# A change to a kernel

A Trainium2 kernel in raw Bass. Each change is traced through the code before it is run; then its result is given, and at the end why.

## The inputs

From the reference program:

~~~python
kernel_name = 'mk_macaron_d1_jaxref_r8_9a9d88'
~~~

The reference program's inputs, by name, type and shape:

~~~text
L0_attn_X: float32 [16, 256, 256]
L0_attn_Wq: float32 [256, 512]
L0_attn_Wk: float32 [256, 256]
L0_attn_Wv: float32 [256, 256]
L0_attn_Wo: float32 [512, 256]
L0_ffn_w_norm: float32 [256]
L0_ffn_w_router: float32 [256, 32]
L0_ffn_w_gate: float32 [32, 256, 176]
L0_ffn_w_up: float32 [32, 256, 176]
L0_ffn_w_down: float32 [32, 176, 256]
L0_ffn_sw_gate: float32 [256, 704]
L0_ffn_sw_up: float32 [256, 704]
L0_ffn_sw_down: float32 [704, 256]
L0_ffn_w_shared_gate: float32 [256, 1]
~~~

## The kernel

This version passes the check below. Parts that the changes do not touch are left out, as marked.

~~~python
from contextlib import ExitStack
import numpy as np
import concourse.bass as bass
from concourse import mybir
ACT = mybir.ActivationFunctionType
ALU = mybir.AluOpType
AX = mybir.AxisListType
F32 = mybir.dt.float32
F32R = mybir.dt.float32r
BF16 = mybir.dt.bfloat16
I32 = mybir.dt.int32
U32 = mybir.dt.uint32
NT = 32
NB = 8
D = 256
E = 32
F = 176
FS = 704
ROW = 264
TRASH = 4096
WEC = 1216
WSC = 1408
class Queue:
    def __init__(self, sem, tokens):
        self.sem, self.tokens, self.items, self.count, self.seen = sem, tokens, [], 0, {}
    def wait(self, keys):
        for key in keys:
            sem, value = self.tokens[key]
            if self.seen.get(sem, 0) < value:
                self.items.append((sem, value))
                self.seen[sem] = value
    def __call__(self, build, wait=(), done=None):
        self.wait(wait)
        if done is None:
            self.items.append((build, None, 0))
        else:
            self.count += 1
            self.tokens[done] = (self.sem, self.count)
            self.items.append((build, self.sem, 1))
    def dma(self, build, wait, done, slot):
        self.wait(wait)
        slot[1] += 16
        self.tokens[done] = (slot[0], slot[1])
        self.items.append((build, slot[0], 16))
    def emit(self, engine):
        for item in self.items:
            if len(item) == 2:
                engine.wait_ge(*item)
            else:
                build, sem, step = item
# ... lines 51 to 71 stand in the diff
    sem = lambda name: top.enter_context(nc.semaphore(name))
    PE, DVE, ACTQ, POOL, SP = (Queue(sem("done_" + n), T) for n in ("pe", "dve", "act", "pool", "sp"))
    def slot(name):
# ... lines 75 to 82 stand in the diff
    NF = 2
    rows_d = [dram(f"rows{f}", [TRASH + 128, ROW]) for f in range(NF)]
    acc_d = [[dram(f"acc{f}_{i}", [TRASH + 128, D]) for i in range(2)] for f in range(NF)]
    ht_d = [dram(f"ht{f}", [NB, 128, 2 * 512]) for f in range(NF)]
    sh_d = [dram(f"sh{f}", [4096, D]) for f in range(NF)]
    x2_d = dram("x2", [4096, D])
# ... lines 89 to 95 stand in the diff
    tri = sb("tri", [128, 128], BF16)
    ones = sb("ones", [128, 128], BF16)
    cols = sb("cols", [128, 2])
    wnb = sb("wnb", [128, D])
    wrt = sb("wrt", [128, 2, 64])
    zero = sb("zero", [128, ROW])
    wsh = sb("wsh", [128, 2, WSC], F32R)
    wsl = sb("wsl", [128, 2, WSC], F32R)
    wdh = sb("wdh", [128, 6, D], F32R)
    wdl = sb("wdl", [128, 6, D], F32R)
    sg = sb("sg", [128, NT])
    hf = [sb(f"hf{i}", [128, 2, 512]) for i in range(1)]
# ... lines 108 to 119 stand in the diff
    st = sb("st", [128, 4, 6])
    mv = sb("mv", [128, 4, 2])
    a8 = sb("a8", [128, 2, 4])
    y8 = sb("y8", [128, 2, 4])
# ... lines 124 to 136 left out
    pk = sb("pk", [128, 4, 4])
    am = sb("am", [128, 16, 128], BF16)
    ohx = sb("ohx", [128, 2, 4, 4, 32], BF16)
    lst = sb("lst", [128, 2, 32])
# ... lines 141 to 146 stand in the diff
    gr = [sb(f"gr{i}", [128, ROW]) for i in range(3)]
    gh = [sb(f"gh{i}", [128, 256], F32R) for i in range(2)]
    gl = [sb(f"gl{i}", [128, 256], F32R) for i in range(2)]
    w4 = [sb(f"w4{i}", [128, 4]) for i in range(2)]
    w1 = [sb(f"w1{i}", [128, 1]) for i in range(4)]
    ea = [sb(f"ea{i}", [128, F]) for i in range(2)]
# ... lines 153 to 201 stand in the diff
    load("wsd", stage[:, 2 * WSC:], wsd, "wsd")
    for n, (dst, src) in enumerate([(ident, ident_d), (stagec[0], iota_d), (iotae, iotae_d), (stagec[1], tri_d),
                                    (cols, cols_d)]):
        load("const", dst[:, :], src, "const")
# ... lines 206 to 208 left out
    ACTQ(lambda e: e.activation(wsh[:, :, :].rearrange("p c n -> p (c n)"), stage[:, 0:2 * WSC], ACT.Copy),
         ["ws"], "wsh")
    ACTQ(lambda e: e.activation(wdh[:, :, :].rearrange("p c n -> p (c n)"), stage[:, 2 * WSC:], ACT.Copy),
# ... lines 212 to 218 left out
    DVE(lambda e: e.tensor_copy(tri[:, :], stagec[1][:, :]), [], "tri")
    DVE.wait(["tri"])
    PE.wait(["const", "wsl", "wdl", "tri"])
    POOL.wait(["const", "tri"])
    SP.wait(["tri", "zero"])
    def zero_rows(key, dst, n, cols_):
        src = zero[:, 0:cols_].unsqueeze(1).to_broadcast([128, n, cols_])
        SP.dma(lambda e: e.dma_start(dst.rearrange("(t p) d -> p t d", p=128), src), [], key, slot("z_" + key))
    def pre(f, b, src):
        i = b % 2
        X_, W_, H_, S_ = xt[i], rw[i], htf[i], sc[i]
# ... lines 230 to 236 stand in the diff
            SP.dma(lambda e: e.dma_start(X_[:, :, :], src["x"][512 * b:512 * b + 512, :].rearrange(
                "(j p) d -> p j d", p=128)), wait, k("x"), slot(f"x{i}"))
        @step(1)
        def _():
# ... lines 241 to 245 left out
            DVE(lambda e: e.tensor_scalar(a8[:, 1, :], mv[:, :, 1], 1.0 + 1e-6, 1e-11, op0=ALU.mult, op1=ALU.add),
# ... lines 247 to 259 left out
        def _():
# ... lines 261 to 279 left out
        def _():
# ... lines 281 to 289 left out
        def _():
# ... lines 291 to 306 left out
        def _():
# ... lines 308 to 323 left out
        def _():
# ... lines 325 to 354 left out
        def _():
# ... lines 356 to 378 left out
        def _():
# ... lines 380 to 388 left out
            else:
                DVE(lambda e: e.tensor_tensor(lst[:, :, :].rearrange("p a n -> p (a n)"), bank[:, 7, 0:64],
                                              lst[:, :, :].rearrange("p a n -> p (a n)"), op=ALU.add),
                    [k("lst"), ("list", f, b - 1)], k("list"))
            R["bank", 7] = [k("list")]
        return steps
    def indices(f):
        def fn():
            k = lambda name: (name, f)
            DVE(lambda e: e.tensor_scalar(ixa[:, :], lst[:, 0, :], 0.0, cols[:, 1:2], op0=ALU.is_equal, op1=ALU.mult),
                [("list", f, NB - 1)], k("ixa"))
            DVE(lambda e: e.scalar_tensor_tensor(ixb[:, :], lst[:, 1, :], 128.0, lst[:, 0, :], op0=ALU.mult,
                                                 op1=ALU.add), [], k("ixb"))
# ... lines 402 to 410 stand in the diff
                   [("ht", f, b)] + free(("hf", 0)), ("hf", f, b), slot("hf0"))
        def split(b):
            i = b % 2
            for c in range(2):
                ACTQ(lambda e, c=c: e.activation(hh[i][:, c, :], hf[0][:, c, :], ACT.Copy),
                     [("hf", f, b)] + free(("hh", i)), ("hh", f, b, c))
                DVE(lambda e, c=c: e.tensor_tensor(hl[i][:, c, :], hf[0][:, c, :], hh[i][:, c, :], op=ALU.subtract),
# ... lines 418 to 430 left out
        def up(b, p):
            def fn():
                i, s3 = p % 2, (6 * b + p) % 3
                k = lambda name: (name, f, b, p)
                S_, H3, L3 = sa[i], ah[s3], al[s3]
                ng = products(b, p, 256 * p, "gate")
                if p < 5:
                    ACTQ(lambda e: e.activation(S_[:, :], bank[:, ng, :], ACT.Silu), [k("gate")] + free(("sa", i)),
                         k("silu"))
                    R["bank", ng] = [k("silu")]
                    nu = products(b, p, 256 * p + 128, "up")
                    DVE(lambda e: e.tensor_tensor(S_[:, :], S_[:, :], bank[:, nu, :], op=ALU.mult),
                        [k("up"), k("silu")], k("a"))
                    R["bank", nu] = [k("a")]
                    ACTQ(lambda e: e.activation(H3[:, :], S_[:, :], ACT.Copy), [k("a")] + free(("ah", s3)), k("ah"))
                    DVE(lambda e: e.tensor_tensor(L3[:, :], S_[:, :], H3[:, :], op=ALU.subtract),
                        [k("ah")] + free(("ah", s3)), k("al"))
                else:
                    ACTQ(lambda e: e.activation(S_[0:64, :], bank[0:64, ng, :], ACT.Silu),
                         [k("gate")] + free(("sa", i)), k("silu"))
                    DVE(lambda e: e.tensor_tensor(S_[0:64, :], S_[0:64, :], bank[64:128, ng, :], op=ALU.mult),
                        [k("silu")], k("a"))
                    R["bank", ng] = [k("a")]
                    ACTQ(lambda e: e.activation(H3[0:64, :], S_[0:64, :], ACT.Copy), [k("a")] + free(("ah", s3)),
                         k("ah"))
                    DVE(lambda e: e.tensor_tensor(H3[64:128, :], S_[0:64, :], H3[0:64, :], op=ALU.subtract),
                        [k("ah")] + free(("ah", s3)), k("al"))
                R["sa", i] = [k("al"), k("ah")]
                if p == 5:
                    R["hh", b % 2] = [k("gate")]
            return fn
        def down(b, p):
            def fn():
                s3 = (6 * b + p) % 3
                H3, L3 = ah[s3], al[s3]
                for j in range(4):
                    o = bank[:, 3 + j // 2, 256 * (j % 2):256 * (j % 2) + 256]
                    tok = slice(128 * j, 128 * j + 128)
                    if p < 5:
                        terms = [(H3[:, tok], wdh[:, p, :]), (H3[:, tok], wdl[:, p, :]), (L3[:, tok], wdh[:, p, :])]
                    else:
                        terms = [(H3[:, tok], wdh[:, 5, :]), (H3[0:64, tok], wdl[0:64, 5, :])]
# ... lines 473 to 495 left out
        def finish(b, j, t, o):
# ... lines 497 to 502 left out
            DVE(lambda e: e.scalar_tensor_tensor(so[j][:, :], o, sg[:, t:t + 1], av[i][:, 0, :], op0=ALU.mult,
                                                 op1=ALU.add), [("down", f, b, 5, j | 1), ("avs", f, t), ("sg", f, b)]
                + free(("so", j)), ("so", f, t))
            R["av", i] = [("so", f, t)]
            SP.dma(lambda e: e.dma_start(sink[128 * t:128 * t + 128, :], so[j][:, :]), [("so", f, t)],
                   ("out", f, t), slot(f"so{j}"))
            R["so", j] = [("out", f, t)]
        def prep(b):
            def fn():
                fetch(b)
                split(b)
            return fn
# ... lines 515 to 530 stand in the diff
            def fn(e):
                i, (lo, hi) = e % 2, PART[n]
                SP.dma(lambda q: q.dma_start(wf[i][:, lo:hi], we[e][:, lo:hi]), free(("wf", i, n)), ("wf", f, e, n),
                       slot(f"wf{i}_{n}"))
# ... lines 535 to 541 stand in the diff
        def split_w(n):
            def fn(e):
                i, (lo, hi) = e % 2, PART[n]
                ACTQ(lambda q: q.activation(wh[i][:, lo:hi], wf[i][:, lo:hi], ACT.Copy),
                     [("wf", f, e, n)] + free(("wh", i, n)), ("wh", f, e, n))
                DVE(lambda q: q.tensor_tensor(wl[i][:, lo:hi], wf[i][:, lo:hi], wh[i][:, lo:hi], op=ALU.subtract),
                    [("wh", f, e, n)] + free(("wh", i, n)), ("wl", f, e, n))
                R["wf", i, n] = [("wl", f, e, n)]
            return fn
        def rows_T(e):
# ... lines 552 to 567 left out
        def gate_up(e):
# ... lines 569 to 578 left out
            ACTQ(lambda q: q.activation(ea[i][:, :], bank[:, GU, 0:F], ACT.Silu), [k("gu")] + free(("ea", i)),
                 k("es"))
            DVE(lambda q: q.tensor_tensor(ea[i][:, :], ea[i][:, :], bank[:, GU, F:2 * F], op=ALU.mult),
                [k("es")], k("ea"))
            R["bank", GU] = [k("ea")]
            R["wh", i, 0] = [k("gu")]
# ... lines 585 to 602 stand in the diff
            terms = []
            for a, w in ((eh, wh), (eh, wl), (el, wh)):
                terms.append((a[i][:, 0:128], w[i][:, 704:960]))
                terms.append((a[i][0:48, 128:256], w[i][0:48, 960:1216]))
            for m, (a, w) in enumerate(terms):
                PE(lambda q, a=a, w=w, m=m: q.matmul(bank[:, YB, 0:256], a, w, start=(m == 0), stop=(m == 5)),
                   [k("el"), ("wl", f, e, 1)] + (free(("bank", YB)) if m == 0 else []), k("y") if m == 5 else None)
            R["eh", i] = [k("y")]
            R["wh", i, 1] = [k("y")]
            ACTQ(lambda q: q.activation(ye[y][:, :], bank[:, YB, 0:256], ACT.Copy, scale=w1[y][:, :]),
                 [k("y"), k("w1")] + free(("ye", y)), k("ye"))
            R["bank", YB] = [k("ye")]
            R["w1", y] = [k("ye")]
            wait = [k("ye")]
            if e >= 2:
                wait.append(("add", f, e - 2))
            else:
                wait += [("acc", f, b) for b in range(NB)] + ["z_acc%d_0" % f, "z_acc%d_1" % f]
            POOL.dma(lambda q: q.indirect_dma_start(acc_d[f][e % 2], bass.IndirectOffsetOnAxis(ap=idx[:, e:e + 1],
                                                                                               axis=0),
                                                    ye[y][:, :], None, compute_op=ALU.add), wait, k("add"),
                     slot(f"add{e % 2}"))
            R["ye", y] = [k("add")]
# ... lines 626 to 640 stand in the diff
            SP.dma(lambda e, a=a: e.dma_start(av[i][:, a, :], acc_d[f][a][128 * t:128 * t + 128, :]),
                   [("adds", f), ("adds0", f)] + free(("av", i)), ("av", f, t, a), slot(f"av{i}_{a}"))
        SP.dma(lambda e: e.dma_start(so[j][:, :], sh_d[f][128 * t:128 * t + 128, :]),
               [("sh", f, t)] + free(("so", j)), ("shl", f, t), slot(f"so{j}"))
        POOL(lambda e: e.tensor_tensor(av[i][:, 0, :], av[i][:, 0, :], av[i][:, 1, :], op=ALU.add),
             [("av", f, t, 0), ("av", f, t, 1)], ("avs", f, t))
        DVE(lambda e: e.tensor_tensor(so[j][:, :], so[j][:, :], av[i][:, 0, :], op=ALU.add),
            [("avs", f, t), ("shl", f, t)], ("sum", f, t))
        R["av", i] = [("sum", f, t)]
# ... lines 650 to 689 stand in the diff
                "(j p) d -> p j d", p=128)), [("sh", 0, t) if partial(n) else ("out", 0, t) for t in (2 * n, 2 * n + 1)]
                + free(("xa", i)), ("xa", n), slot(f"xa{i}"))
            if partial(n):
                for a in range(2):
                    SP.dma(lambda e, a=a: e.dma_start(ax[a][:, :, :], acc_d[0][a][256 * n:256 * n + 256, :].rearrange(
                        "(j p) d -> p j d", p=128)), [("adds", 0), ("adds0", 0)] + free(("ax", a)), ("ax", n, a),
                        slot(f"ax{a}"))
        def norm(n):
# ... lines 698 to 729 left out
        def hT(n):
# ... lines 731 to 742 left out
        PASS = [(0, 0), (1, 0), (0, 1)]
        def value(n):
# ... lines 745 to 753 left out
            ACTQ(lambda e: e.activation(vv[i][:, :, :], bank[:, 5, :].rearrange("p (t n) -> p t n", t=2), ACT.Copy),
                 [k("vp")] + free(("vv", i)), k("v"))
            R["bank", 5] = [k("v")]
        def unit(n, u, bk):
            k = lambda name: (name, n, u)
            w, x = (wqh, wql), (hth, htl)
            for h in range(2):
                for m, (a, b, c) in enumerate([(a, b, c) for a, b in PASS for c in range(2)]):
                    PE(lambda e, h=h, m=m, a=a, b=b, c=c: e.matmul(
                        bank[:, bk, 256 * h:256 * h + 256], w[a][:, c, 256 * u + 128 * h:256 * u + 128 * h + 128],
                        x[b][:, c, :], start=(m == 0), stop=(m == 5)),
                       [("hl", n), "wql"] + free(("bank", bk)), k("qp"))
            i = (3 * n + u) % 2
            P_ = bank[:, bk, :].rearrange("p (h n) -> p h n", h=2)
            cos, sin = cs[:, 0, :], cs[:, 1, :]
            DVE(lambda e: e.tensor_tensor(t1[i][:, :, :], P_, cos.unsqueeze(1).to_broadcast([128, 2, 256]),
                                          op=ALU.mult), [k("qp"), "cs"] + free(("t1", i)), k("t1"))
            DVE(lambda e: e.scalar_tensor_tensor(t2[:, 0, :], P_[:, 1, :], -1.0, sin, op0=ALU.mult, op1=ALU.mult),
                free("t2"), k("t2a"))
            DVE(lambda e: e.tensor_tensor(t2[:, 1, :], P_[:, 0, :], sin, op=ALU.mult), free("t2"), k("t2"))
            R["bank", bk] = [k("t2")]
            POOL(lambda e: e.tensor_tensor(t1[i][:, :, :], t1[i][:, :, :], t2[:, :, :], op=ALU.add), [k("t2")],
                 k("rot"))
            R["t2"] = [k("rot")]
            Q_ = qhl[i]
            DVE(lambda e: e.tensor_copy(Q_[:, 0, :, :], t1[i][:, :, :]), [k("rot")] + free(("qhl", i)), k("qh"))
# ... lines 780 to 785 stand in the diff
            R["qhl", i] = [k("qk")]
        def stack(n, u):
            src = qk_d[n % 2][u].rearrange("(d n) -> d n", n=2048)
            if u == 2:
                i, name, parts = n % 2, "ks", ((0, 32, 0, 32), (32, 96, 0, 64))
                dst = ks[i]
            else:
                i, name, parts = u, "qs", ((0, 64, 0, 64), (64, 96, 0, 32))
                dst = qs[i]
            for lo, hi, a, b in parts:
                SP.dma(lambda e, lo=lo, hi=hi, a=a, b=b: e.dma_start(
                    dst[lo:hi, :, :].rearrange("p h n -> p (h n)").bitcast(F32), src[a:b, :]),
                    [("qk", n, u)] + free((name, i)), ("stk", n, u), slot(f"{name}{i}"))
            R["qk", n % 2, u] = [("stk", n, u)]
        def scores(n, m):
            k = lambda name: (name, n, m)
            g, K_, Q_, P_ = m // 2, ks[n % 2], qs[m // 2], pp[(4 * n + m) % 2]
# ... lines 803 to 822 left out
            for b in range(3):
# ... lines 824 to 827 left out
                POOL(lambda e, v_=v_, pat=pat: e.affine_select(out=v_, in_=v_, pattern=pat, compare_op=ALU.is_ge,
                                                               fill=0.0, base=0, channel_multiplier=-1),
                     [k("exp")], k("p"))
        def pv(n, m):
            k = lambda name: (name, n, m)
            g, V_, P_ = m // 2, vv[n % 2], pp[(4 * n + m) % 2]
            for part in range(2):
                for what in ("y", "s"):
                    for v in range(2):
                        kv = 2 * m + v
                        j = kv % 4
                        if what == "y":
                            q, bk, l = 32 * j, 3, V_[:, part, 32 * kv:32 * kv + 32]
                        else:
                            q, bk, l = 32 * ((j + 2) % 4), 4, onec[:, g, :]
# ... lines 843 to 848 left out
                        else:
                            o = bank[q:q + 32, bk, :].rearrange("p (r n) -> p r n", r=2)[:, :, 128:256]
                            r_ = P_[:, 1, 256 * v:256 * v + 256].rearrange("p (r n) -> p r n", r=2)
                            first = False
                        PE(lambda e, o=o, l=l, r_=r_, first=first, part=part, what=what: e.matmul(
                            o, l, r_, start=first, stop=(part == 1), skip_group_check=True),
# ... lines 855 to 888 stand in the diff
        def scale_y(n, g):
            k = lambda name: (name, n, g)
# ... lines 891 to 957 stand in the diff
        for n, (s, v) in enumerate(DS.values()):
            T["lastd", n] = (s, v)
# ... lines 960 to 992 stand in the diff
            PE.emit(e)
        @block.vector
        def _(e):
            DVE.emit(e)
        @block.scalar
        def _(e):
            ACTQ.emit(e)
        @block.gpsimd
        def _(e):
            POOL.emit(e)
        @block.sync
        def _(e):
            SP.emit(e)
            for s, value in DS.values():
                e.wait_ge(s, value)
    top.close()
def layouts(inputs):
# ... lines 1010 to 1033 left out
    wqkv = np.concatenate([u.transpose(0, 2, 1).reshape(D, 256) for u in units] + [g["L0_attn_Wv"]], 1)
    wqkv = wqkv.reshape(2, 128, 1024).transpose(1, 0, 2).reshape(128, -1)
    wo = g["L0_attn_Wo"].reshape(2, 4, 2, 32, D).transpose(1, 3, 0, 2, 4).reshape(128, 4 * D)
    p = np.arange(128)
    tri = (p[:, None] < p[None, :]).astype(f32)
# ... lines 1039 to 1053 left out
def kernel(**inputs):
# ... lines 1055 to 1058 left out
    for name, a in layouts(inputs).items():
        a = np.ascontiguousarray(a)
        arrays[f"in_{name}_dram"] = a
        args.append(nc.dram_tensor(f"in_{name}_dram", a.shape, mybir.dt.from_np(a.dtype), kind="ExternalInput").ap())
# ... lines 1063 to 1066 left out
~~~

## The check

Each version is built for the chip and then run in the instruction-level simulator with its race detector on. The run must end, and the outputs must be finite and agree with the reference within bounds. A version can fail by a data race, a semaphore race, a deadlock, NaN or inf, wrong values, a read of memory that it has not written, or a refusal by the build. The simulator fills memory that was never written with NaN and refuses most reads of bytes that still belong to an earlier tile.

## Change 1, to the kernel above

~~~diff
--- before.py
+++ after.py
@@ -51,21 +51,20 @@
                 ins = build(engine)
                 if sem is not None:
                     ins.then_inc(sem, step)
-def merge(*lists):
-    tagged = []
-    for n, steps in enumerate(lists):
-        total = sum(w for w, _ in steps) or 1.0
-        at = 0.0
-        for w, fn in steps:
-            tagged.append(((at + 0.5 * w) / total, n, len(tagged), w, fn))
-            at += w
-    tagged.sort(key=lambda s: s[:3])
-    return [(w, fn) for _, _, _, w, fn in tagged]
-def run(steps):
-    for _, fn in steps:
-        fn()
+def schedule(timed, filler):
+    timed = sorted(((due, n, cost, fn) for n, (due, cost, fn) in enumerate(timed)), key=lambda x: x[:2])
+    now, order, f = 0.0, [], 0
+    for due, _, cost, fn in timed:
+        while now < due and f < len(filler) and filler[f][0] < due:
+            start, c, g = filler[f]
+            now = max(now, start) + c
+            order.append(g)
+            f += 1
+        now = max(now, due if cost else now) + cost
+        order.append(fn)
+    return order + [g for _, _, g in filler[f:]]
 def macaron_kernel(nc, X, ws, wsd, we, wr, wnorm, wqkv, wo, ident_d, iota_d, iotae_d, tri_d, cols_d,
-                   sel_d, cs_d, out):
+                   sel_d, cs_d, out, only=None, F0=4.0, PP=12.5, E0=140.0, EP=3.8, A0=270.0, AP_=17.2, QW=200.0):
     T, R, DS = {}, {}, {}
     top = ExitStack()
     bank = top.enter_context(nc.psum_tensor("banks", [128, 8, 512], F32))
@@ -75,8 +74,6 @@
         if name not in DS:
             DS[name] = [sem("dma_" + name), 0]
         return DS[name]
-    def alloc(ctx):
-        return lambda name, shape, dt=F32: ctx.enter_context(nc.sbuf_tensor(name, shape, dt))
     def free(res):
         return R.get(res, [])
     dram = lambda name, shape: nc.dram_tensor("d_" + name, shape, F32, kind="Internal").ap()
@@ -89,7 +86,15 @@
     qk_d = [[dram(f"qk{i}_{u}", [2 * 32 * 8 * 256]) for u in range(3)] for i in range(2)]
     sm_d = [dram(f"sm{i}", [2, 4, 512]) for i in range(2)]
     rc_d = [dram(f"rc{i}", [2, 4096]) for i in range(2)]
-    sb = alloc(top)
+    class Region:
+        def __init__(self, base):
+            self.base = self.at = base
+        def __call__(self, name, shape, dt=F32):
+            size = int(np.prod(shape[1:])) * (2 if dt == BF16 else 4)
+            t = nc.alloc_sbuf_tensor_at(name, shape, dt, offset=self.at)
+            self.at += (size + 31) // 32 * 32
+            return t
+    sb = Region((nc.sbuf_base + 31) // 32 * 32)
     ident = sb("ident", [128, 128])
     iota = sb("iota", [128, 128], BF16)
     iotae = sb("iotae", [128, 32])
@@ -108,12 +113,12 @@
     hh = [sb(f"hh{i}", [128, 2, 512], F32R) for i in range(2)]
     hl = [sb(f"hl{i}", [128, 2, 512], F32R) for i in range(2)]
     sa = [sb(f"sa{i}", [128, 512]) for i in range(2)]
+    so = [sb(f"so{i}", [128, D]) for i in range(4)]
+    av = [sb(f"av{i}", [128, 2, D]) for i in range(2)]
+    base_b = sb.at
     ah = [sb(f"ah{i}", [128, 512], F32R) for i in range(3)]
     al = [sb(f"al{i}", [128, 512], F32R) for i in range(3)]
-    so = [sb(f"so{i}", [128, D]) for i in range(4)]
-    av = [sb(f"av{i}", [128, 2, D]) for i in range(2)]
-    fctx = ExitStack()
-    sb = alloc(fctx)
+    base_c = sb.at
     xt = [sb(f"xt{i}", [128, 4, D]) for i in range(2)]
     rw = [sb(f"rw{i}", [128, 4, ROW]) for i in range(2)]
     htf = [sb(f"htf{i}", [128, 2, 512]) for i in range(2)]
@@ -141,6 +146,8 @@
     ixa = sb("ixa", [128, 32])
     ixb = sb("ixb", [128, 32])
     idx = sb("idx", [128, 32], U32)
+    base_d = max(sb.at, base_c + 36864)
+    sb = Region(base_d)
     wf = [sb(f"wf{i}", [128, WEC]) for i in range(2)]
     wh = [sb(f"wh{i}", [128, WEC], F32R) for i in range(2)]
     wl = [sb(f"wl{i}", [128, WEC], F32R) for i in range(2)]
@@ -153,49 +160,53 @@
     eh = [sb(f"eh{i}", [128, 256], F32R) for i in range(2)]
     el = [sb(f"el{i}", [128, 256], F32R) for i in range(2)]
     ye = [sb(f"ye{i}", [128, D]) for i in range(4)]
-    fctx.close()
-    wctx = ExitStack()
-    stage = alloc(wctx)("stage", [128, 2 * WSC + 6 * D])
-    stagec = [alloc(wctx)(f"stagec{i}", [128, 128]) for i in range(2)]
-    wctx.close()
-    actx = ExitStack()
-    sb = alloc(actx)
+    base_e = max(sb.at, base_d + 45056)
+    sb = Region(base_b)
+    yu = [[sb(f"yu{i}_{g}", [128, 512]) for g in range(2)] for i in range(2)]
+    sm = sb("sm", [128, 512])
+    rcb = sb("rcb", [16, 512], F32R)
+    assert sb.at <= base_c
+    sb = Region(base_c)
     wqh = sb("wqh", [128, 2, 1024], F32R)
     wql = sb("wql", [128, 2, 1024], F32R)
+    qhl = [sb(f"qhl{i}", [128, 2, 2, 256], F32R) for i in range(2)]
+    t1 = [sb(f"t1{i}", [128, 2, 256]) for i in range(2)]
+    t2 = sb("t2", [128, 2, 256])
+    hn = sb("hn", [128, 2, D])
+    hth = sb("hth", [128, 2, 256], F32R)
+    htl = sb("htl", [128, 2, 256], F32R)
+    assert sb.at <= base_d
+    sb = Region(base_d)
+    ks = [sb(f"ks{i}", [96, 8, 256], F32R) for i in range(2)]
+    qs = [sb(f"qs{i}", [96, 8, 256], F32R) for i in range(2)]
+    xa = [sb(f"xa{i}", [128, 2, D]) for i in range(4)]
+    ax = [sb(f"ax{i}", [128, 2, D]) for i in range(2)]
+    assert sb.at <= base_e
+    sb = Region(base_e)
     woh = sb("woh", [128, 4, D], F32R)
     wol = sb("wol", [128, 4, D], F32R)
-    with ExitStack() as wctx:
-        astage = alloc(wctx)("astage", [128, 3072])
-    ks = [sb(f"ks{i}", [96, 8, 256], F32R) for i in range(2)]
-    qs = [sb(f"qs{i}", [96, 8, 256], F32R) for i in range(2)]
     cs = sb("cs", [128, 2, 256])
     selw = sb("selw", [16, 2, 128])
     selr = sb("selr", [16, 2, 128], F32R)
     onec = sb("onec", [128, 2, 32])
-    xa = [sb(f"xa{i}", [128, 2, D]) for i in range(4)]
-    ax = [sb(f"ax{i}", [128, 2, D]) for i in range(2)]
-    hn = sb("hn", [128, 2, D])
-    hth = sb("hth", [128, 2, 256], F32R)
-    htl = sb("htl", [128, 2, 256], F32R)
+    base_g = sb.at
+    vv = [sb(f"vv{i}", [128, 2, 256]) for i in range(2)]
+    pp = [sb(f"pp{i}", [128, 3, 512]) for i in range(2)]
+    yh = [sb(f"yh{i}", [128, 512], F32R) for i in range(2)]
+    yl = [sb(f"yl{i}", [128, 512], F32R) for i in range(2)]
     ast = sb("ast", [128, 2, 6])
     amv = sb("amv", [128, 2, 2])
     a2 = sb("a2", [128, 2])
     y2 = sb("y2", [128, 2])
     t2_ = sb("t2_", [128, 2])
     nm2 = [sb(f"nm2{i}", [128, 2, 2]) for i in range(2)]
-    t1 = [sb(f"t1{i}", [128, 2, 256]) for i in range(2)]
-    t2 = sb("t2", [128, 2, 256])
-    qhl = [sb(f"qhl{i}", [128, 2, 2, 256], F32R) for i in range(2)]
-    vv = [sb(f"vv{i}", [128, 2, 256]) for i in range(2)]
-    pp = [sb(f"pp{i}", [128, 3, 512]) for i in range(2)]
-    yu = [sb(f"yu{i}", [128, 512]) for i in range(2)]
-    yh = [sb(f"yh{i}", [128, 512], F32R) for i in range(2)]
-    yl = [sb(f"yl{i}", [128, 512], F32R) for i in range(2)]
-    sm = sb("sm", [128, 512])
     rc = [sb(f"rc{i}", [128, 32]) for i in range(2)]
     rhl = [sb(f"rhl{i}", [128, 2, 32], F32R) for i in range(2)]
-    rcb = sb("rcb", [16, 512], F32R)
-    actx.close()
+    print("sbuf end", sb.at, nc.sbuf_usable_end)
+    sb = Region(base_g)
+    stage = sb("stage", [128, 2 * WSC + 6 * D])
+    stagec = [sb(f"stagec{i}", [128, 128]) for i in range(2)]
+    astage = Region(base_g)("astage", [128, 3072])
     def load(key, dst, src, name):
         SP.dma(lambda e: e.dma_start(dst, src), [], key, slot(name))
     load("ws", stage[:, 0:2 * WSC], ws, "ws")
@@ -230,7 +241,7 @@
         k = lambda name: (name, f, b)
         steps = []
         def step(w):
-            return lambda fn: steps.append((w, fn))
+            return steps.append
         @step(0.1)
         def _():
             wait = free(("xt", i)) + [(n, f, b) for n in src["ready"] if (n, f, b) in T]
@@ -402,9 +413,9 @@
             DVE(lambda e: e.scalar_tensor_tensor(idx[:, :], ixb[:, :], -1.0, ixa[:, :], op0=ALU.add, op1=ALU.add),
                 [k("ixb")] + free("idx"), k("idx"))
             R["lst"] = [k("idx")]
-        return [(0.1, fn)]
-    def shared(f, held, sink):
-        steps, lag = [], []
+        return fn
+    def shared(f, held, sink, ready):
+        steps = []
         seq = [0]
         def fetch(b):
             SP.dma(lambda e: e.dma_start(hf[0][:, :, :].rearrange("p c n -> p (c n)"), ht_d[f][b]),
@@ -515,16 +526,16 @@
         todo = [(b, p) for b in range(NB) for p in range(6)]
         for n, (b, p) in enumerate(todo):
             if b == 0 and p == 0:
-                steps.append((0.1, prep(0)))
-            steps.append((2.6 if p < 5 else 1.3, up(b, p)))
+                steps.append((ready(0), 0.0, prep(0)))
+            steps.append((ready(b), 2.6 if p < 5 else 1.3, up(b, p)))
             if p == 2 and b + 1 < NB:
-                steps.append((0.0, prep(b + 1)))
+                steps.append((ready(b + 1), 0.0, prep(b + 1)))
             if n >= 2:
-                steps.append((1.3, down(*todo[n - 2])))
-        steps.append((1.3, down(*todo[-2])))
-        steps.append((1.3, down(*todo[-1])))
+                steps.append((0.0, 1.3, down(*todo[n - 2])))
+        steps.append((0.0, 1.3, down(*todo[-2])))
+        steps.append((0.0, 1.3, down(*todo[-1])))
         return steps
-    def experts(f):
+    def experts(f, start, period):
         GU, TT, YB = 5, 6, 7
         PART = ((0, 704), (704, WEC))
         def fetch_w(n):
@@ -535,7 +546,7 @@
             return fn
         def fetch_g(e):
             g = e % 3
-            deps = [("rows", f, b) for b in range(NB)] + ["z_rows"] if e == 0 else []
+            deps = [("rows", f, b) for b in range(NB)] + ["z_rows%d" % f] if e == 0 else []
             POOL.dma(lambda q: q.indirect_dma_start(gr[g][:, :], None, rows_d[f],
                                                     bass.IndirectOffsetOnAxis(ap=idx[:, e:e + 1], axis=0)),
                      [("idx", f)] + deps + free(("gr", g)), ("gr", f, e), slot(f"gr{g}"))
@@ -585,18 +596,18 @@
         def act_T(e):
             i = e % 2
             k = lambda name: (name, f, e)
-            PE(lambda q: q.transpose(bank[:, TT, 256:384], ea[i][:, 0:128], ident[:, :]),
-               [k("ea")] + free(("bank", TT)), k("eT0"))
-            PE(lambda q: q.transpose(bank[0:48, TT, 384:512], ea[i][:, 128:176], ident[:, :]), [], k("eT"))
+            PE(lambda q: q.transpose(bank[:, YB, 256:384], ea[i][:, 0:128], ident[:, :]),
+               [k("ea")] + free(("bank", YB)), k("eT0"))
+            PE(lambda q: q.transpose(bank[0:48, YB, 384:512], ea[i][:, 128:176], ident[:, :]), [], k("eT"))
             R["ea", i] = [k("eT")]
-            ACTQ(lambda q: q.activation(eh[i][:, 0:128], bank[:, TT, 256:384], ACT.Copy), [k("eT")] + free(("eh", i)),
+            ACTQ(lambda q: q.activation(eh[i][:, 0:128], bank[:, YB, 256:384], ACT.Copy), [k("eT")] + free(("eh", i)),
                  k("eh0"))
-            ACTQ(lambda q: q.activation(eh[i][0:48, 128:256], bank[0:48, TT, 384:512], ACT.Copy), [], k("eh"))
-            DVE(lambda q: q.tensor_tensor(el[i][:, 0:128], bank[:, TT, 256:384], eh[i][:, 0:128], op=ALU.subtract),
+            ACTQ(lambda q: q.activation(eh[i][0:48, 128:256], bank[0:48, YB, 384:512], ACT.Copy), [], k("eh"))
+            DVE(lambda q: q.tensor_tensor(el[i][:, 0:128], bank[:, YB, 256:384], eh[i][:, 0:128], op=ALU.subtract),
                 [k("eh")] + free(("eh", i)), k("el0"))
-            DVE(lambda q: q.tensor_tensor(el[i][0:48, 128:256], bank[0:48, TT, 384:512], eh[i][0:48, 128:256],
+            DVE(lambda q: q.tensor_tensor(el[i][0:48, 128:256], bank[0:48, YB, 384:512], eh[i][0:48, 128:256],
                                           op=ALU.subtract), [k("eh")], k("el"))
-            R["bank", TT] = [k("el")]
+            R["bank", YB] = [k("el")]
         def down(e):
             i, y = e % 2, e % 4
             k = lambda name: (name, f, e)
@@ -626,15 +637,9 @@
             if e == E - 1:
                 T["adds", f] = T["add", f, e]
                 T["adds0", f] = T["add", f, e - 1]
-        stages = [(0, 0.0, fetch_w(0)), (1, 0.0, fetch_g), (2, 0.1, split_w(0)), (2, 0.0, fetch_w(1)),
-                  (3, 0.3, rows_T), (4, 0.9, gate_up), (4, 0.1, split_w(1)), (5, 0.3, act_T), (6, 0.7, down)]
-        steps = []
-        for s in range(E + 7):
-            for off, w, fn in reversed(stages):
-                e = s - off
-                if 0 <= e < E:
-                    steps.append((w, lambda fn=fn, e=e: fn(e)))
-        return steps
+        stages = [(-10.5, 0.0, fetch_w(0)), (-7.0, 0.0, fetch_w(1)), (-7.0, 0.0, fetch_g), (-4.0, 0.0, split_w(0)),
+                  (0.0, 0.0, split_w(1)), (0.0, 0.25, rows_T), (2.0, 0.9, gate_up), (4.8, 0.2, act_T), (6.8, 0.6, down)]
+        return [(start + period * e + off, cost, lambda fn=fn, e=e: fn(e)) for e in range(E) for off, cost, fn in stages]
     def combine(f, t, sink):
         i, j = t % 2, t % 4
         for a in range(2):
@@ -650,40 +655,34 @@
         SP.dma(lambda e: e.dma_start(sink[128 * t:128 * t + 128, :], so[j][:, :]), [("sum", f, t)],
                ("out", f, t), slot(f"so{j}"))
         R["so", j] = [("out", f, t)]
-    def ffn(f, src, held, sink, phase_a):
-        sh = shared(f, held, sink)
-        pres = [pre(f, b, src) for b in range(NB)]
-        order = []
-        for s in range(NB + 2):
-            plan = [(s - 2, (7,)), (s - 1, (3,)), (s, (0, 1)), (s - 1, (4,)), (s - 2, (8,)), (s, (2,)), (s - 1, (5, 6))]
-            for b, which in plan:
-                if 0 <= b < NB:
-                    order += [pres[b][x] for x in which]
-        at, cut = 0.0, []
-        total = sum(w for w, _ in sh)
-        bounds = [phase_a / NB * total, (NB - len(held)) / NB * total]
-        parts = [[], [], []]
-        for w, fn in sh:
-            at += w
-            parts[sum(at > x for x in bounds)].append((w, fn))
-        head, body = order[:9], order[9:]
-        return head + merge(body, parts[0]) + indices(f) + merge(experts(f), parts[1]), parts[2]
+    PRE_AT = [(-3.0, 0.0), (0.0, 0.0), (4.3, 0.0), (10.0, 0.9), (11.7, 0.6), (13.2, 0.2), (14.8, 0.0), (20.0, 0.1),
+              (25.0, 1.0)]
+    def ffn(f, src, t0, pre_period, exp_at, exp_period):
+        timed = []
+        for b in range(NB):
+            for (off, cost), fn in zip(PRE_AT, pre(f, b, src)):
+                timed.append((t0 + pre_period * b + off, cost, fn))
+        timed.append((t0 + pre_period * (NB - 1) + 26.5, 0.0, indices(f)))
+        return timed + experts(f, exp_at, exp_period)
     SCALE = 1.0 / (16.0 * 50.0)
-    def attention(partial):
+    def attention(partial, t0, period):
         def prepare():
-            SP.dma(lambda e: e.dma_start(astage[:, 0:2048], wqkv), [], "wqkv", slot("wqkv"))
+            SP.dma(lambda e: e.dma_start(astage[:, 0:2048], wqkv), ["wsl", "wdl", "tri"], "wqkv", slot("wqkv"))
             SP.dma(lambda e: e.dma_start(astage[:, 2048:3072], wo), [], "wo", slot("wo"))
             SP.dma(lambda e: e.dma_start(cs[:, :, :].rearrange("p c n -> p (c n)"), cs_d), [], "cs", slot("cs"))
             SP.dma(lambda e: e.dma_start(selw[:, :, :].rearrange("p c n -> p (c n)"), sel_d), [], "sel", slot("sel"))
-            for name, key, lo, hi, (h_, l_) in (("wqkv", "wq", 0, 2048, (wqh, wql)), ("wo", "wo2", 2048, 3072, (woh, wol))):
-                hv, lv = (x[:, :, :].rearrange("p c n -> p (c n)") for x in (h_, l_))
-                ACTQ(lambda e, hv=hv, lo=lo, hi=hi: e.activation(hv, astage[:, lo:hi], ACT.Copy), [name], key + "h")
-                DVE(lambda e, hv=hv, lv=lv, lo=lo, hi=hi: e.tensor_tensor(lv, astage[:, lo:hi], hv, op=ALU.subtract),
-                    [key + "h"], key + "l")
+            split_weights("wo", "wo2", 2048, 3072, woh, wol, [])
             DVE(lambda e: e.tensor_copy(selr[:, :, :], selw[:, :, :]), ["sel"], "selr")
             DVE(lambda e: e.memset(onec[:, :, :], 0.0), [], "onec0")
             for g in range(2):
                 DVE(lambda e, g=g: e.memset(onec[:, g, g:g + 1], 1.0), ["onec0"], "onec")
+        def prepare_q():
+            split_weights("wqkv", "wq", 0, 2048, wqh, wql, [("list", 0, NB - 1), ("rows", 0, NB - 1), ("acc", 0, NB - 1),
+                                                            ("rows", 0, NB - 2), ("acc", 0, NB - 2)])
+        def split_weights(name, key, lo, hi, h_, l_, wait):
+            hv, lv = (x[:, :, :].rearrange("p c n -> p (c n)") for x in (h_, l_))
+            ACTQ(lambda e: e.activation(hv, astage[:, lo:hi], ACT.Copy), [name] + wait, key + "h")
+            DVE(lambda e: e.tensor_tensor(lv, astage[:, lo:hi], hv, op=ALU.subtract), [key + "h"], key + "l")
         def fetch(n):
             i = n % 4
             SP.dma(lambda e: e.dma_start(xa[i][:, :, :], sh_d[0][256 * n:256 * n + 256, :].rearrange(
@@ -780,6 +779,10 @@
             DVE(lambda e: e.tensor_tensor(Q_[:, 1, :, :], t1[i][:, :, :], Q_[:, 0, :, :], op=ALU.subtract),
                 [k("qh")], k("ql"))
             R["t1", i] = [k("ql")]
+        def unit_out(n, u):
+            k = lambda name: (name, n, u)
+            i = (3 * n + u) % 2
+            Q_ = qhl[i]
             dst = qk_d[n % 2][u].rearrange("(l h p n) -> p l h n", l=2, h=2, p=128)
             SP.dma(lambda e: e.dma_start(dst, Q_[:, :, :, :].bitcast(F32)), [k("ql")] + free(("qk", n % 2, u)),
                    k("qk"), slot(f"qk{i}"))
@@ -855,34 +858,39 @@
                            [k("p"), ("v", n), "onec"] + free(("bank", bk)), k(what))
             R["pp", (4 * n + m) % 2] = [k("s")]
             if m % 2:
-                ACTQ(lambda e: e.activation(yu[g][:, :], bank[:, 3, :], ACT.Copy), [k("y")] + free(("yu", g)),
+                ACTQ(lambda e: e.activation(yu[n % 2][g][:, :], bank[:, 3, :], ACT.Copy), [k("y")] + free(("yu", n % 2, g)),
                      ("yu", n, g))
                 R["bank", 3] = [("yu", n, g)]
             if m == 3:
                 R["vv", n % 2] = [k("y")]
                 ACTQ(lambda e: e.activation(sm[:, :], bank[:, 4, :], ACT.Copy), [k("s")] + free("sm"), ("sm", n))
                 R["bank", 4] = [("sm", n)]
-                i = n % 2
-                for g_ in range(2):
-                    src = sm[g_:128:32, :]
-                    SP.dma(lambda e, g_=g_, src=src: e.dma_start(sm_d[i][g_], src), [("sm", n)] + free(("smd", i)),
-                           ("smd", n), slot("smd"))
-                R["sm"] = [("smd", n)]
-        def recip(n):
+        def sums_out(n):
+            i = n % 2
+            for g in range(2):
+                src = sm[g:128:32, :]
+                SP.dma(lambda e, g=g, src=src: e.dma_start(sm_d[i][g], src), [("sm", n)] + free(("smd", i)),
+                       ("smd", n), slot("smd"))
+            R["sm"] = [("smd", n)]
+        def sums_in(n):
             i = n % 2
             SP.dma(lambda e: e.dma_start(rc[i][:, :], sm_d[i].rearrange("g j (a b) -> (g j a) b", b=32)),
                    [("smd", n)] + free(("rc", i)), ("rcl", n), slot(f"rcl{i}"))
             R["smd", i] = [("rcl", n)]
+        def recip(n):
+            i = n % 2
             DVE(lambda e: e.reciprocal(rc[i][:, :], rc[i][:, :]), [("rcl", n)], ("rc", n))
             DVE(lambda e: e.tensor_copy(rhl[i][:, 0, :], rc[i][:, :]), [("rc", n)] + free(("rhl", i)), ("rh", n))
             DVE(lambda e: e.tensor_tensor(rhl[i][:, 1, :], rc[i][:, :], rhl[i][:, 0, :], op=ALU.subtract),
                 [("rh", n)], ("rl", n))
             R["rc", i] = [("rl", n)]
-        def recip2(n):
+        def recip_out(n):
             i = n % 2
             SP.dma(lambda e: e.dma_start(rc_d[i].rearrange("l (p b) -> p l b", p=128), rhl[i][:, :, :].bitcast(F32)),
                    [("rl", n)] + free(("rcd", i)), ("rcd", n), slot(f"rcd{i}"))
             R["rhl", i] = [("rcd", n)]
+        def recip_in(n):
+            i = n % 2
             SP.dma(lambda e: e.dma_start(rcb[:, :].bitcast(F32), rc_d[i].rearrange("l (r q) -> (l r) q", q=512)),
                    [("rcd", n)] + free("rcb"), ("rcb", n), slot("rcb"))
             R["rcd", i] = [("rcb", n)]
@@ -891,67 +899,50 @@
             bk = 6
             PE(lambda e: e.matmul(bank[:, bk, :], selr[:, g, :], rcb[:, :], start=True, stop=True),
                [("rcb", n), "selr"] + free(("bank", bk)), k("bc"))
-            DVE(lambda e: e.tensor_tensor(yu[g][:, :], yu[g][:, :], bank[:, bk, :], op=ALU.mult),
+            DVE(lambda e: e.tensor_tensor(yu[n % 2][g][:, :], yu[n % 2][g][:, :], bank[:, bk, :], op=ALU.mult),
                 [k("bc"), k("yu")], k("yn"))
             R["bank", bk] = [k("yn")]
-            ACTQ(lambda e: e.activation(yh[g][:, :], yu[g][:, :], ACT.Copy), [k("yn")] + free(("yh", g)), k("yh"))
-            DVE(lambda e: e.tensor_tensor(yl[g][:, :], yu[g][:, :], yh[g][:, :], op=ALU.subtract),
+            ACTQ(lambda e: e.activation(yh[g][:, :], yu[n % 2][g][:, :], ACT.Copy), [k("yn")] + free(("yh", g)), k("yh"))
+            DVE(lambda e: e.tensor_tensor(yl[g][:, :], yu[n % 2][g][:, :], yh[g][:, :], op=ALU.subtract),
                 [k("yh")] + free(("yh", g)), k("yl"))
-            R["yu", g] = [k("yl")]
+            R["yu", n % 2, g] = [k("yl")]
             if g == 1:
                 R["rcb"] = [k("bc")]
-        def project(n):
-            k = lambda name: (name, n)
+        def project(n, t):
             y, w = (yh, yl), (woh, wol)
-            for t in range(2):
-                terms = [(a, b, g, r) for g in range(2) for a, b in PASS for r in range(2)]
-                for m, (a, b, g, r) in enumerate(terms):
-                    PE(lambda e, t=t, m=m, a=a, b=b, g=g, r=r: e.matmul(
-                        bank[:, 7, 256 * t:256 * t + 256], y[b][g][:, 256 * r + 128 * t:256 * r + 128 * t + 128],
-                        w[a][:, 2 * g + r, :], start=(m == 0), stop=(m == 11)),
-                       [("yl", n, g), "wo2l"] + free(("bank", 7)), ("o", n))
+            terms = [(a, b, g, r) for g in range(2) for a, b in PASS for r in range(2)]
+            for m, (a, b, g, r) in enumerate(terms):
+                PE(lambda e, m=m, a=a, b=b, g=g, r=r: e.matmul(
+                    bank[:, 7, 256 * t:256 * t + 256], y[b][g][:, 256 * r + 128 * t:256 * r + 128 * t + 128],
+                    w[a][:, 2 * g + r, :], start=(m == 0), stop=(m == 11)),
+                   [("yl", n, g), "wo2l"] + (free(("bank", 7)) if t == 0 else []), ("o", n))
+            if t == 0:
+                return
             for g in range(2):
                 R["yh", g] = [("o", n)]
             i = n % 4
             DVE(lambda e: e.tensor_tensor(xa[i][:, :, :], xa[i][:, :, :],
                                           bank[:, 7, :].rearrange("p (t n) -> p t n", t=2), op=ALU.add),
-                [("o", n)], ("x2", n))
+                [("o", n), ("hn", n)], ("x2", n))
             R["bank", 7] = [("x2", n)]
+        def out(n):
+            i = n % 4
             SP.dma(lambda e: e.dma_start(x2_d[256 * n:256 * n + 256, :].rearrange("(j p) d -> p j d", p=128),
-                                         xa[i][:, :, :]), [("x2", n), ("hn", n)], ("x2d", n), slot(f"x2{i}"))
+                                         xa[i][:, :, :]), [("x2", n)], ("x2d", n), slot(f"x2{i}"))
             R["xa", i] = [("x2d", n)]
-        B = 16
-        slots = []
-        for s in range(B + 5):
-            steps = []
-            def add(n, fn, *a):
-                if 0 <= n < B:
-                    steps.append((1.0, lambda: fn(n, *a)))
-            add(s - 3, scores, 0)
-            add(s - 1, norm)
-            add(s - 4, scale_y, 0)
-            add(s - 4, scale_y, 1)
-            add(s - 1, hT)
-            add(s - 3, scores, 1)
-            add(s - 3, pv, 0)
-            add(s - 1, unit, 2, 6)
-            add(s - 3, scores, 2)
-            add(s - 3, pv, 1)
-            add(s - 1, unit, 0, 5)
-            add(s - 3, scores, 3)
-            add(s - 3, pv, 2)
-            add(s - 1, unit, 1, 6)
-            add(s - 4, project)
-            add(s, fetch)
-            add(s - 3, pv, 3)
-            add(s - 1, value)
-            add(s - 1, stack, 2)
-            add(s - 3, recip)
-            add(s - 3, recip2)
-            add(s - 2, stack, 0)
-            add(s - 2, stack, 1)
-            slots.append(steps)
-        return prepare, slots
+        S0 = 24.0
+        plan = [(-4.5, 0, fetch), (0.0, 0, norm), (9.0, 0.45, hT), (10.5, 1.3, unit, 2, 6), (12.5, 1.3, unit, 0, 5),
+                (15.0, 1.3, unit, 1, 6), (17.0, 1.3, value), (15.5, 0, unit_out, 2), (18.0, 0, unit_out, 0),
+                (20.0, 0, unit_out, 1), (18.2, 0, stack, 2), (20.6, 0, stack, 0), (22.8, 0, stack, 1)]
+        plan += [(S0 + 4.3 * m, 0.65, scores, m) for m in range(4)]
+        plan += [(S0 + 6.3 + 4.3 * m, 1.45, pv, m) for m in range(4)]
+        P = S0 + 21.5
+        plan += [(P, 0, sums_out), (P + 2.5, 0, sums_in), (P + 4.8, 0, recip), (P + 5.7, 0, recip_out),
+                 (P + 8.0, 0, recip_in), (P + 10.3, 0.22, scale_y, 0), (P + 10.6, 0.22, scale_y, 1),
+                 (P + 13.5, 1.3, project, 0), (P + 15.0, 1.3, project, 1), (P + 17.5, 0, out)]
+        timed = [(t0 + period * n + off, cost, lambda fn=fn, n=n, a=a: fn(n, *a)) for n in range(16)
+                 for off, cost, fn, *a in plan]
+        return prepare, prepare_q, timed
     def settle(queues=(PE, DVE, ACTQ, POOL, SP)):
         for n, q in enumerate(queues):
             T["last", n] = (q.sem, q.count)
@@ -960,33 +951,27 @@
         keys = [("last", n) for n in range(5)] + [("lastd", n) for n in range(len(DS))]
         for q in queues:
             q.wait(keys)
-    zero_rows("z_rows", rows_d[0][TRASH:TRASH + 128, :], 1, ROW)
-    f = 0
-    for a in range(2):
-        lo = 0 if a else TRASH
-        zero_rows(f"z_acc{f}_{a}", acc_d[f][a][lo:, :], (TRASH + 128 - lo) // 128, D)
-    src = {"x": X, "ready": []}
-    steps, tail = ffn(0, src, {7}, sh_d[0], 4)
-    run(steps)
-    run(tail)
-    settle()
-    prepare, slots = attention(lambda n: n < 14)
+    HELD = {7}
+    for f in range(NF):
+        zero_rows(f"z_rows{f}", rows_d[f][TRASH:TRASH + 128, :], 1, ROW)
+        for a in range(2):
+            lo = 0 if a else TRASH
+            zero_rows(f"z_acc{f}_{a}", acc_d[f][a][lo:, :], (TRASH + 128 - lo) // 128, D)
+    prepare, prepare_q, att = attention(lambda n: n < 14, A0, AP_)
     prepare()
-    for sl in slots:
-        run(sl)
+    timed = ffn(0, {"x": X, "ready": []}, F0, PP, E0, EP) + [(QW, 0.0, prepare_q)] + att
+    fill = shared(0, HELD, sh_d[0], lambda b: F0 + PP * b + 17.0)
+    for fn in schedule(timed, fill):
+        fn()
     settle()
     R.clear()
-    src = {"x": x2_d, "ready": []}
-    zero_rows("z_rows1", rows_d[1][TRASH:TRASH + 128, :], 1, ROW)
-    for a in range(2):
-        lo = 0 if a else TRASH
-        zero_rows(f"z_acc1_{a}", acc_d[1][a][lo:, :], (TRASH + 128 - lo) // 128, D)
-    steps, tail = ffn(1, src, {7}, out, 4)
-    run(steps)
-    run(tail[:9])
+    timed = ffn(1, {"x": x2_d, "ready": []}, 0.0, PP, E0, EP)
+    fill = shared(1, HELD, out, lambda b: PP * b + 17.0)
+    order = schedule(timed, fill)
+    for fn in order:
+        fn()
     for t in range(28):
         combine(1, t, out)
-    run(tail[9:])
     with nc.Block() as block:
         @block.tensor
         def _(e):
~~~

### Trace

**Step 1, the hunks in order.**
- `merge`/`run` become `schedule(timed, filler)`, ordered by due time.
- `alloc` goes. `Region` places SBUF tensors at explicit offsets.
- `so`, `av` move ahead of `ah`, `al`.
- Overlays: base_b (`ah`/`al` under `yu`/`sm`/`rcb`), base_c (pre buffers under `wqh`…`htl`), base_d (expert buffers under `ks`, `qs`, `xa`, `ax`), base_g (`stage`, `astage` under `vv`, `pp`…).
- `step` returns `steps.append`; `indices` returns `fn`; `shared` gets ready times.
- Experts: `z_rows%d`, `act_T` moves from bank 6 to bank 7 (YB), stages get times.
- `ffn`, `PRE_AT`: timed pre steps.
- Attention: `prepare`/`prepare_q`; `unit` is cut into `unit` and `unit_out`; `yu` doubles; `sums_out`, `sums_in`, `recip_out`, `recip_in`, `out` split off; `project` per t; a timed `plan`.
- The driver merges FFN 0 and attention with no `settle()` between.

**Step 2, space.** Persistent tensors come to 71744 bytes, and `ah`+`al` add 12288. `yu` 8192 + `sm` 2048 + `rcb` 2048 = 12288 just meets its assert. Region c attention: 16384+8192+4096+2048+2048+4096 = 36864. Region d attention: 32768+8192+4096 = 45056; its expert side is 46240. With base_d at its minimum the end is about 205280 plus the base, against roughly 212992. The pre region has omitted lines, so the total cannot be closed, but nothing printed exceeds the limit.

**Step 3, startup staging.** Does `astage` overwrite `stage` too early? SP waits on `["wsl", "wdl", "tri"]`, the last DVE readers; `wsl` and `wdl` themselves follow the ACT copies. Later `vv` and `pp` cover `astage`: ACT writes them after PE results, and `unit` waits on `"wql"`. Ordered.

**Step 4, bank 7 in experts.** For e=0, `act_T` is due at +4.8 and `down` at +6.8; `act_T(1)` is at +8.6. `act_T` waits on `free(("bank", YB))`, i.e. `ye(e-1)`, and `down` waits on `k("el")`. For e=31 the order is the same. This alternates cleanly. Buffers: `split_w(0)(e)` at -4.0 follows `gate_up(e-2)` at -5.6; `split_w(1)(e)` at 0 follows `down(e-2)` at -0.8. The releases exist when asked for.

**Step 5, weights over pre buffers.** `wqh`/`wql` cover `xt` and most of `rw`. `prepare_q` at 200 waits on `list`, `rows`, `acc` of block 7 and `rows`, `acc` of block 6. Pre ends near 116.5. No gap is visible in the printed waits. `idx` may lie under `hn`/`hth`/`htl`, but `norm` follows the `ax` load, which waits on `("adds", 0)`.

**Step 6, `xa[0]` over `gh`/`gl`.** `xa[0]` occupies 32768–34816 of region d; `gh[0]`, `gh[1]` and the start of `gl[0]` are there (32352 on). `fetch(0)` is due at 265.5 and its first DMA waits only on `("sh", 0, 0)` and `("sh", 0, 1)`. Could it overtake `gate_up(31)`, due at 259.8? Adding the schedule: the filler starts at 21 with 1.9 idle; filler before `down(6,5)` costs 158.6, pre 20.7, experts 61.8, so `down(6,5)` is emitted at 264.0, after `gate_up(31)`. If its block's sh stores (omitted lines) wait on that result, SP is held past the reads. The margin is slight and partly rests on unseen lines; no fault is claimed. The `ax` load behind it then blocks SP on the adds.

**Step 7, held block.** `finish(7)` needs `("adds", f)` to exist in `T`. Expert 31's `down` is due at 264.6 and `down(7,5)` is emitted at about 284.6. It exists.

**Step 8, `unit` and `unit_out`.** Which `qhl` slot does each unit take? `i = (3 * n + u) % 2`. For n=0: u=2 gives 0, u=0 gives 0, u=1 gives 1. For n=1: u=2 gives 1, u=0 gives 1, u=1 gives 0. So units 2 and 0 of one n always share a slot.

The plan has `(10.5, 1.3, unit, 2, 6), (12.5, 1.3, unit, 0, 5)` but `(15.5, 0, unit_out, 2)`. With n=1 (base 287.2): unit 2 at 297.7, unit 0 at 299.7, `unit_out` 2 at 302.7. The due-time sort emits unit 0 before the store of unit 2.

**Step 9, does any wait protect the slot?** The writer is `DVE(... tensor_copy(Q_[:, 0, :, :], t1[i]...), [k("rot")] + free(("qhl", i)), k("qh"))`. `R["qhl", i] = [k("qk")]` now belongs to `unit_out`. When unit(1,0) is built, `R["qhl", 1]` still holds `("qk", 0, 1)`, the store of an earlier unit. There is no dependence on `("qk", 1, 2)`, which does not exist yet. The store waits only on `[k("ql")] + free(("qk", n % 2, u))`, that is `ql` of (1,2). Unit(1,0) on DVE may write slot 1 while the DMA reads it, or before.

**Step 10, could another SP wait order them?** For n=0 the tail of the filler, with `finish(7)`, may put a later DVE token in the SP queue. For n=1 nothing printed between 299.7 and 302.7 makes SP wait on a DVE count past unit(1,0)'s writes: the `fetch` and `unit_out` steps there wait on DMAs, on an earlier Pool token or on earlier DVE tokens. The middle trip n=8 has slots 0 and 0 again, and n=15 has 1 and 1. Even where an unrelated wait did order them, the stored K would be unit 0's Q, hence wrong values.

**Step 11, the other attention reuse.** `yu` by n%2 (69.0 against 56.1), `xa` over four (64.3 against 63.0), `rcb`, `ks`, `qs`, `vv`, `pp` all have their releasing step emitted earlier. `project(n,1)` at 60.5 precedes `hT(n+3)` at 60.6, so bank 7 stays whole even if `hT` uses it.

**Step 12, weighing.** The `qhl` overwrite recurs for every n, and from n=1 on it has no closing wait: a DVE write and a DMA read of the same SBUF bytes, unordered. The Trainium skill's overview page says that engines run in parallel and synchronise only through semaphores, so program text order between DVE and SP gives nothing. Wrong K values would follow too, but the race should be met first. The forecast is a data race on `qhl`.

Verdict before the run: it fails with a data race (chance of passing: 4 in 100).

### Result

The version failed with a semaphore race.

~~~text
SemaphoreRace: SP (I-16146) waits for semaphore $148 dma_qk0 >= 16, which can be met by SP (I-16143) (incremented it to 16) and also by SP (I-16144) (incremented it to 32): on hardware the wait may pass after either.
~~~

## Trying a fix

Step 8 found the root: units 2 and 0 share slot 0, and unit 0 is emitted before the store of unit 2. Stores I-16143 and I-16144 therefore raise `dma_qk0` to 16 and 32 unordered; `stack(0, 2)` waits for 16. Slots must follow order 2, 0, 1, with each store emitted before reuse, curing step 9's overwrite too.

~~~diff
--- before.py
+++ after.py
@@ -763,5 +763,5 @@
                         x[b][:, c, :], start=(m == 0), stop=(m == 5)),
                        [("hl", n), "wql"] + free(("bank", bk)), k("qp"))
-            i = (3 * n + u) % 2
+            i = (3 * n + (u + 1) % 3) % 2
             P_ = bank[:, bk, :].rearrange("p (h n) -> p h n", h=2)
             cos, sin = cs[:, 0, :], cs[:, 1, :]
@@ -782,5 +782,5 @@
         def unit_out(n, u):
             k = lambda name: (name, n, u)
-            i = (3 * n + u) % 2
+            i = (3 * n + (u + 1) % 3) % 2
             Q_ = qhl[i]
             dst = qk_d[n % 2][u].rearrange("(l h p n) -> p l h n", l=2, h=2, p=128)
@@ -933,5 +933,5 @@
         S0 = 24.0
         plan = [(-4.5, 0, fetch), (0.0, 0, norm), (9.0, 0.45, hT), (10.5, 1.3, unit, 2, 6), (12.5, 1.3, unit, 0, 5),
-                (15.0, 1.3, unit, 1, 6), (17.0, 1.3, value), (15.5, 0, unit_out, 2), (18.0, 0, unit_out, 0),
+                (15.0, 1.3, unit, 1, 6), (17.0, 1.3, value), (14.5, 0, unit_out, 2), (18.0, 0, unit_out, 0),
                 (20.0, 0, unit_out, 1), (18.2, 0, stack, 2), (20.6, 0, stack, 0), (22.8, 0, stack, 1)]
         plan += [(S0 + 4.3 * m, 0.65, scores, m) for m in range(4)]
~~~

Consecutive units now alternate slots, and every `unit_out` is emitted before its slot returns: unit 2's store at 14.5 precedes unit 1 at 15.0. The next writer waits for that store, so the next increment follows the counted one. No SBUF is added, and every new wait names a token emitted earlier, so no deadlock. The overlays, notably `xa[0]` over `gh` and `gl`, rest partly on left-out lines and could hide another race. Chance of passing: 71 in 100.

The patched version passed the check.

The run confirms that the semaphore race is gone and no other is reported; it was not run on a chip. The patch cures the fault: each later store on a `qk` semaphore comes after the counted one, through DVE's slot wait. It gives up a little of the delay of `unit_out` 2, now before unit 1. Neither the renumbering nor the move to 14.5 was run alone.

## Why change 1 failed

For a wait for at least a count on a semaphore that only DMAs raise, an uncounted increment must be ordered after the wait or after the increments it counts. Before the change, units 2 and 0 shared a slot too, but the old `unit` set `R["qhl", i]` beside its store, so DVE's next use of the slot supplied that order. The Trainium skill's DMA page agrees that DMAs sharing a semaphore can fill each other's count. A chip could load stale K from `qk_d`.

The trace in hindsight. Steps 8 to 10 found the lost release `R["qhl", i] = [k("qk")]` but took only its consequence for the SBUF bytes. The store just above it in `unit_out` names `slot(f"qk{i}")`, and no step counted that semaphore. Step 10 let n=0 go because a later DVE token might order SP. Such a token could order DVE's writes against the store, but it does nothing to separate the two stores' increments.

Counting the increments on that semaphore for n=0 alone was enough. Step 12 also assumed that the byte race would be met first, without weighing any semaphore. The `qhl` overwrite it described does stand in the failing code, though the run stopped on the semaphore. The patched version has neither fault: there unit 0 takes the other slot, and unit 1 is built after `unit_out` 2.

To carry over. When a DMA and the buffer release that follows it are moved to a later scheduled step, check both the bytes of the slot and the DMA's semaphore. For each wait on that semaphore, look for an increment that it does not count and that is ordered neither after the wait nor after the increments it counts, since the lost release may have been all that kept two DMAs on that semaphore apart.
